# A change to a kernel

A Trainium2 kernel in raw Bass for eight cores. Each change is traced through the code before it is run; then its result is given, and at the end why.

## The inputs

From the reference program:

~~~python
kernel_name = 'mk_macaron_d1_jaxref_r4_f9b17d'
~~~

The reference program's inputs, by name, type and shape, before any split over the cores:

~~~text
L0_attn_x: float32 [4, 512, 512]
L0_attn_Wq: float32 [2048, 512]
L0_attn_Wk: float32 [2048, 512]
L0_attn_Wv: float32 [2048, 512]
L0_attn_Wa: float32 [2048, 512]
L0_attn_ba: float32 [2048]
L0_attn_Wb: float32 [16, 512]
L0_attn_bb: float32 [16]
L0_attn_qconv_w: float32 [2048, 4]
L0_attn_qconv_b: float32 [2048]
L0_attn_kconv_w: float32 [2048, 4]
L0_attn_kconv_b: float32 [2048]
L0_attn_vconv_w: float32 [2048, 4]
L0_attn_vconv_b: float32 [2048]
L0_attn_Wg: float32 [2048, 512]
L0_attn_Wo: float32 [512, 2048]
L0_attn_ln_w: float32 [128]
L0_attn_ln_b: float32 [128]
L0_ffn_lut: float32 [16]
L0_ffn_gate_idx: int32 [1376, 512]
L0_ffn_up_idx: int32 [1376, 512]
L0_ffn_down_idx: int32 [512, 1376]
~~~

## The kernel

This version passes the check below. Parts that the changes do not touch are left out, as marked.

~~~python
from contextlib import ExitStack
import concourse.bass as bass
from concourse import mybir
F32 = mybir.dt.float32
F32R = mybir.dt.float32r
BF16 = mybir.dt.bfloat16
I32 = mybir.dt.int32
U8 = mybir.dt.uint8
U16 = mybir.dt.uint16
ALU = mybir.AluOpType
ACT = mybir.ActivationFunctionType
CORES = 8
P = 128
B, T, HID = 4, 512, 512
H, D, K = 16, 128, 4
N = H
INTER, LUT = 1376, 16
# ... lines 18 to 20 left out
TT = T // P
# ... lines 22 to 24 left out
SUP, BLK = 32, 8
NB = SUP // BLK
NSUP = T // SUP
# ... lines 28 to 33 left out
def mid(ap, axis, n):
    a = ap.unsqueeze(axis)
    shape = list(a.shape)
    shape[axis] = n
    return a.broadcast_to(shape)
def after(eng, sem, n):
    if n > 0:
        eng.wait_ge(sem, n)
class Space:
    def __init__(self, nc, ctx, tag):
        self.nc, self.ctx, self.tag = nc, ctx, tag
    def sb(self, name, shape, dt=F32):
        return self.ctx.enter_context(self.nc.sbuf_tensor(f"{self.tag}_{name}", shape, dt))
    def ps(self, name, n=1, shape=(P, 512), dt=F32):
        t = [self.ctx.enter_context(self.nc.psum_tensor(f"{self.tag}_{name}{j}", list(shape), dt)) for j in range(n)]
# ... lines 49 to 51 left out
    def sems(self, name, n):
        return [self.sem(f"{name}{j}") for j in range(n)]
def identity_step(pool, ident, sem):
    pool.memset(ident[:, :], 0.0).then_inc(sem, 1)
    pool.wait_ge(sem, 1)
    pool.affine_select(out=ident[:, :], in_=ident[:, :], compare_op=ALU.not_equal, fill=1.0, base=0,
                       pattern=[[-1, P]], channel_multiplier=1).then_inc(sem, 1)
def row_stats(dve, x, n, st, mv, ve, stats):
# ... lines 60 to 65 left out
    dve.tensor_scalar(ve[:, :], mv[:, :, 1], EPS, None, ALU.add).then_inc(stats, 1)
# ... lines 67 to 73 left out
ACT_CAND = 3
def quantised_ffn(nc, xt, ident, x, lut, idx_d, gu_d, wd_d, W, w, w_in):
    with ExitStack() as ctx:
# ... lines 77 to 102 left out
        idx_in = s_.sems("idx_in", 2)
# ... lines 104 to 113 left out
        look = s_.sem("look")
        stored = s_.sems("stored", 2)
# ... lines 116 to 121 left out
        FIRST = LUT // 2 - ACT_CAND
        STEP = FIRST + 3
# ... lines 124 to 132 left out
        def buffer_free(eng, p):
            if p >= 2:
                eng.wait_ge(stored[p % 2], 16 * (p // 2))
                if p - 2 < OT:
                    eng.wait_ge(up_done, p - 1)
                else:
                    eng.wait_ge(o_done, TT * (p - 1 - OT))
# ... lines 140 to 148 left out
        def _(sp):
# ... lines 150 to 157 left out
            for p in range(1, PIECES + 1):
# ... lines 159 to 161 left out
                sp.wait_ge(look, STEP * (q + 1))
                dst = gu_d[:, start(q):start(q) + width(q)] if q < OT else wd_d[:, start(q) - GU:start(q) - GU + width(q)]
                sp.dma_start(dst, lev[q % 2][:, 0, 0:width(q)]).then_inc(stored[q % 2], 16)
                if p == 1:
                    for h in range(2):
                        sp.dma_start(w[h][:, :, :, :], W[h]).then_inc(w_in[h], 16)
# ... lines 168 to 170 left out
        def _(pool):
            identity_step(pool, ident, consts_done)
# ... lines 173 to 179 left out
        def _(pe):
            pe.wait_ge(consts_done, 2)
            pe.wait_ge(xn_done, TT)
            for k in range(KH):
                for t in range(TT):
                    last = pe.transpose(po[k][:, t * P:(t + 1) * P], xn[:, t, k * P:(k + 1) * P], ident[:, :])
                last.then_inc(tp_done, 1)
            pe.wait_ge(tp_free, KH)
            for o in range(OT):
                m = rows(o)
                pe.wait_ge(look, STEP * (o + 1))
# ... lines 191 to 195 left out
            for p in range(OT, PIECES):
                pe.wait_ge(look, STEP * (p + 1))
# ... lines 198 to 207 left out
        def _(act):
# ... lines 209 to 215 left out
                for i, (scale, by) in enumerate(DROP):
                    shifted(upper[i][:, 0:w], idx[u][:, 0:w], scale, by).then_inc(upper_done, 1)
            def spread_bits(p, i):
                if p == 0:
                    act.wait_ge(tp_free, KH)
                if i:
                    after(act, look, STEP * p)
                    if p > OT:
                        act.wait_ge(h_done, OT)
                else:
                    after(act, look, STEP * (p - (1 if p > OT else 2)) + FIRST + 2)
                act.wait_ge(upper_done, 2 * p + i + 1)
                shifted(bits_of(p, i), upper[i][:, 0:width(p)], BYTE, -BASE * BYTE).then_inc(mask_done, 1)
# ... lines 229 to 235 stand in the diff
                        act.activation(words[:, h::2], m0[u][:, 0:w], ACT.Identity, bias=half_of[:, j, 0, h:h + 1],
                                       scale=less[:, j, h:h + 1]).then_inc(cand_done, 1)
            def silu(o):
                m = rows(o)
                act.wait_ge(gate_done, o + 1)
                after(act, h_done, o)
                act.activation(sil[0:m, :], pg[0:m, :], ACT.Silu).then_inc(sil_done, 1)
            act.wait_ge(consts_done, 3 + len(SHIFTS))
            act.wait_ge(tab_done, 3)
            for p in range(PIECES):
                drop_bits(p)
                if 0 < p <= OT:
                    spread_bits(p, 0)
# ... lines 249 to 251 left out
                if p == 0:
                    for k in range(KH):
                        act.wait_ge(tp_done, k + 1)
                        act.activation(xnT[:, k, :], po[k][:, :], ACT.Copy).then_inc(tp_free, 1)
                if p == 0 or p > OT:
                    spread_bits(p, 0)
                spread_bits(p, 1)
        @block.vector
        def _(dve):
            def bit0(p):
                u, w = p % 2, width(p)
                dve.wait_ge(idx_in[u], 16 * (p // 2 + 1))
                if p >= 2:
                    dve.wait_ge(look, STEP * (p - 2) + FIRST)
                    dve.wait_ge(cand_done, 2 * ACT_CAND * (p - 1))
                dve.tensor_scalar(m0[u][:, 0:w], idx[u][:, 0:w], 31, 31, ALU.logical_shift_left, ALU.arith_shift_right)\
                   .then_inc(bit_done, 1)
# ... lines 269 to 277 stand in the diff
                u, w = p % 2, width(p)
                n = STEP * p + FIRST
                dve.wait_ge(cand_done, 2 * ACT_CAND * (p + 1))
                for bit in (3, 2, 1):
                    c = 1 << (bit - 1)
                    dve.wait_ge(mask_done, 2 * p + (2 if bit == 1 else 1))
                    dve.wait_ge(look, n)
                    dve.copy_predicated(lev[u][:, 0:c, 0:w], mid(mask_of(p, bit), 1, c), lev[u][:, c:2 * c, 0:w]).then_inc(look, 1)
                    n += 1
            def hidden(o):
                m = rows(o)
                dve.wait_ge(sil_done, o + 1)
                dve.wait_ge(up_done, o + 1)
# ... lines 291 to 312 left out
            for t in range(TT):
                dve.wait_ge(o_done, TT * (WP - 1) + t + 1)
                dve.scalar_tensor_tensor(xt[:, t, :], po[t][:, :], 0.5, xt[:, t, :], ALU.mult, ALU.add).then_inc(y_done, 1)
MATS = "kvqag"
BACK = K // 2 * 2
def projections(nc, xt, ident, w, w_in, x1, live, k_d, v_d, a_d, q_d, g_d, b_d, gk_d, gq_d, W, cw_d, ba, Wb, bb):
    with ExitStack() as ctx:
# ... lines 320 to 331 left out
        be = s_.sb("be", [H, 2, T])
# ... lines 333 to 353 left out
        out = s_.sems("out", 2)
# ... lines 355 to 365 left out
        def cols(m):
            return {"q": (T - TL - BACK, T), "g": (T - TL, T)}.get(m, (0, T))
# ... lines 368 to 430 left out
        def _(pe):
            pe.wait_ge(xn_done, TT)
            for k in range(KH):
                after(pe, tp_free, k - 1)
                for t in range(TT):
                    last = pe.transpose(tp[k % 2][:, t * P:(t + 1) * P], xn[:, t, k * P:(k + 1) * P], ident[:, :])
# ... lines 437 to 458 left out
            for n, (h, m) in enumerate(UNITS):
# ... lines 460 to 472 left out
                if n == 0:
                    pe.wait_ge(b_done, 2)
                    for f in range(FT):
                        last = pe.transpose(tp[1][:, f * N:(f + 1) * N], be[:, 1, f * P:(f + 1) * P], ident[0:H, 0:H])
# ... lines 477 to 483 left out
        def _(act):
            def load_w(h):
                after(act, wl_done, M * (h - 1))
                act.dma_start(w[h % 2][:, :, :, :], W[h]).then_inc(w_in[h % 2], 16)
            def split_w(n):
# ... lines 489 to 491 left out
                act.activation(wh[h % 2][:, i, :, :], w[h % 2][:, i, :, :], ACT.Copy).then_inc(wh_done, 1)
            for n in range(M):
                split_w(n)
            for k in range(KH):
                act.wait_ge(tp_done, k + 1)
                act.activation(xh[:, k, :], tp[k % 2][:, :], ACT.Copy).then_inc(xh_done, 1)
                act.activation(xnT[:, k, :], tp[k % 2][:, :], ACT.Copy).then_inc(tp_free, 1)
# ... lines 499 to 504 left out
            for n, (h, m) in enumerate(UNITS):
# ... lines 506 to 526 left out
                if m == "a":
                    act.wait_ge(silu_done, conv_no(M * h) + 1)
                    after(act, gram_mm, h - 1)
                    act.activation(kc[h % 2][:, :].rearrange("p (c t) -> p c t", t=SUP), res_of(h, "k"), ACT.Copy).then_inc(kc_done, 1)
                if n == 0:
                    act.wait_ge(nbT_mm, 1)
                    act.activation(nbT[:, :, :].rearrange("p f n -> p (f n)"), tp[1][:, 0:FT * N], ACT.Copy).then_inc(nbT_done, 1)
# ... lines 534 to 536 left out
        def _(dve):
# ... lines 538 to 548 left out
            dve.tensor_scalar(be[:, 1, :], be[:, 0, :], -1.0 / D, None, ALU.mult).then_inc(b_done, 1)
# ... lines 550 to 561 left out
            def blocks_of(h):
                dve.wait_ge(gram_cut, 2 * h + 2)
                for out, chunks in ((gk[:, 0:FT - QT + 1, h, :], gm[:, 0:FT - QT + 1, :]), (gk[:, FT - 1:, h, :], gm[:, FT:FT + 1, :]),
                                    (gq[:, :, h, :], gm[:, FT - 1::QT, :])):
                    ins = dve.tensor_reduce(out, chunks.rearrange("p f (b t) -> p f t b", t=BLK), mybir.AxisListType.X, ALU.add)
                ins.then_inc(gram_done, 1)
            for n, (h, m) in enumerate(UNITS):
# ... lines 569 to 580 left out
                for j in range(1, K):
                    if j > 1:
                        dve.wait_ge(taps, (K - 2) * c + j - 1)
                    ins = dve.scalar_tensor_tensor(yt[:, j:wdt], p[:, 0:wdt - j], cw[:, h, i, K - 1 - j:K - j], yt[:, j:wdt],
                                                   ALU.mult, ALU.add)
# ... lines 586 to 593 left out
def scan(nc, k_d, v_d, a_d, q_d, b_d, gk_d, gq_d, o, al_d):
    with ExitStack() as ctx:
        s_ = Space(nc, ctx, "sc")
        GR = 2
        HG = N // GR
        HEADS = [slice(g * HG, (g + 1) * HG) for g in range(GR)]
        TILE = P // SUP
        TG = HG // TILE
        CB = HG * BLK
        two = lambda name, shape: [s_.sb(f"{name}{u}", shape) for u in range(2)]
# ... lines 604 to 607 left out
        Dp = s_.sb("Dp", [P, NB, N, BLK, BLK + 1])
# ... lines 609 to 616 left out
        Gq = two("Gq", [P, NB, BLK, N, BLK])
# ... lines 618 to 620 left out
        zt = two("zt", [P, 2, HG, SUP])
        W = two("W", [P, NB - 1, HG, BLK])
        WF = two("WF", [P, HG, SUP])
        wS = two("wS", [CB, D])
        wF = two("wF", [P, TG, D])
        X = [s_.sb(f"X{g}", [CB, NB - 1, 2, HG * (SUP - BLK)]) for g in range(GR)]
        kx = s_.sb("kx", [P, NB, N, BLK])
        XF = [s_.sb(f"XF{g}", [P, TG, 2, TILE * SUP]) for g in range(GR)]
        kS = two("kS", [P, GR * TG, D])
        S = two("S", [P, HG, D])
        aT = s_.sb("aT", [N, D])
        Ab = s_.sb("Ab", [P, N, D])
        ident = s_.sb("ident", [P, P])
        busy = s_.sb("busy", [P, 512], BF16)
        mask = s_.sb("mask", [CB, HG])
        mask_t = s_.sb("mask_t", [P, TILE])
        pU = s_.ps("pU")
        pZ = s_.ps("pZ", GR)
        pC = s_.ps("pC", GR)
        pX = s_.ps("pX")
        pT = s_.ps("pT")
        pW = s_.ps("pW")
        sem, sems = s_.sem, s_.sems
        consts, cleared, busy_set, dec_set = (sem(x) for x in ("consts", "cleared", "busy_set", "dec_set"))
        CONSTS = 8
        KN_SET, D0_SET, SUF_SET, S_SET = (2, 10), 5, 6, 8
        in_done, v_in, gq_in = sems("in_done", 2), sems("v_in", 2), sems("gq_in", 2)
        g_in = sem("g_in")
        kb_done, r_done, dp_step, de_done = (sem(x) for x in ("kb_done", "r_done", "dp_step", "de_done"))
        f_done, n_step = sem("f_done"), sem("n_step")
        x_mm, x_out, kx_done = (sem(x) for x in ("x_mm", "x_out", "kx_done"))
# ... lines 652 to 658 stand in the diff
        block = ctx.enter_context(nc.Block())
        def is_q(c):
            return c >= QSUP
        def nq(c):
            return max(0, c - QSUP)
        def loads(c):
            return 16 * sum(4 if is_q(i) else 3 for i in range(c % 2, c + 1, 2))
# ... lines 666 to 671 stand in the diff
        XALL = XS + GR
        ROWS, SUMS = TILE, 2
        WFS = 2
        LAST = NSUP - 1
        al_no = lambda c: GR + (2 * GR + 1) * c
        kt_no = lambda c, g: g if c == 0 else al_no(c - 1) + 1 + g
        wf_no = lambda c, g: al_no(c) + 1 + GR + g
        def x_no(c, p):
            return p if c == 0 else XS + XALL * (c - 1) + p + min(p // 2, GR)
        def xf_no(c, g):
            return x_no(c + 1, 2 * g + 1) + 1
        def pc(g, c, j):
            c, rem = (c, SUP - (j + 1) * BLK) if j < NB - 1 else (c + 1, SUP)
            w = (1 + is_q(c)) * HG * rem
            return pC[g][:, 0:w].rearrange("p (i n t) -> p i n t", i=1 + is_q(c), n=HG)
        def incoming(g, c, j):
            return pc(g, c, j - 1) if j else pc(g, c - 1, NB - 1)
        def solved(g, c, j):
            return incoming(g, c, j)[:, 0, :, 0:BLK]
        def u_bank(g, b):
            return pZ[g] if b else pU
# ... lines 693 to 700 stand in the diff
        def keys(eng, c):
            u = c % 2
            eng.wait_ge(in_done[u], loads(c))
            if c >= 2:
                eng.wait_ge(x_mm, x_no(c - 2, XS - 1) + 1)
                if c >= 3:
                    eng.wait_ge(x_mm, xf_no(c - 3, GR - 1) + 1)
                for g in range(GR):
                    after(eng, z_mm[g], c - 2)
            eng.tensor_tensor(kbq[u][:, 0, :, :], k[u][:, :, :], b[u][:, 1, :, :], ALU.mult).then_inc(kb_done, 1)
        def decays(eng, c):
            u = c % 2
            if c >= 2:
                for g in range(GR):
                    eng.wait_ge(wf_done[g], WFS * (c - 1))
                    eng.wait_ge(zf[g], NB * (c - 1))
                    if is_q(c - 2):
                        eng.wait_ge(os_done[g], NB * nq(c - 1))
                eng.wait_ge(t_mm, al_no(c - 2) + 1)
# ... lines 720 to 726 stand in the diff
                av = blocks(a[u][:, :, :])[:, :, :, s - 1:s]
                after(eng, dp_step, n if s < BLK else 0)
                dst = Dp[:, :, :, s - 2, s:] if s > 1 else D0[u][:, :, :, 1:]
                eng.tensor_tensor(dst, Dp[:, :, :, s - 1, s:], av.broadcast_to([P, NB, N, BLK + 1 - s]), ALU.mult).then_inc(dp_step, 1)
                n += 1
            for j in range(NB - 1, -1, -1):
                eng.wait_ge(dp_step, n)
                eng.tensor_tensor(suf[u][:, j, :], suf[u][:, j + 1, :], D0[u][:, j, :, BLK], ALU.mult).then_inc(dp_step, 1)
                n += 1
        def solve_rows(eng, c):
            u = c % 2
            eng.wait_ge(g_in, 16 * NB * (c + 1))
            eng.wait_ge(dp_step, DP * (c + 1))
            if c >= 2:
                for g in range(GR):
                    eng.wait_ge(chain[g], CHAIN * (c - 1))
            n = 12 * c
            dec = Dp[:, :, :, :, :].rearrange("p j n s t -> p (j n) s t")
            gram = Gr[:, :, :, :, :].rearrange("p t j n s -> p t (j n) s")
            for h in range(2):
                kn = KN[u][:, h, :, :, :, :].rearrange("p j n t s -> p (j n) t s")
                for t in range(1, HB):
                    at = HB * h + t
                    eng.tensor_tensor(kn[:, :, t, 0:t], gram[:, at - 1, :, HB * h:at], dec[:, :, HB * h:at, at], ALU.mult).then_inc(n_step, 1)
# ... lines 751 to 754 left out
            eng.wait_ge(n_step, n + 6)
            eng.tensor_tensor(pq[:, :, 0:2], f[:, :, 9:15:5], f[:, :, 4:10:5], ALU.mult).then_inc(n_step, 1)
            eng.tensor_tensor(pq[:, :, 2:3], f[:, :, 14:15], f[:, :, 8:9], ALU.mult).then_inc(n_step, 1)
            eng.wait_ge(n_step, n + 8)
            eng.tensor_tensor(f[:, :, 8:14:5], f[:, :, 8:14:5], pq[:, :, 0:2], ALU.add).then_inc(n_step, 1)
            eng.tensor_tensor(f[:, :, 12:13], f[:, :, 12:13], pq[:, :, 2:3], ALU.add).then_inc(n_step, 1)
            eng.wait_ge(n_step, n + 10)
            eng.tensor_tensor(pq[:, :, 2:3], f[:, :, 13:14], f[:, :, 4:5], ALU.mult).then_inc(n_step, 1)
            eng.wait_ge(n_step, n + 11)
            eng.tensor_tensor(f[:, :, 12:13], f[:, :, 12:13], pq[:, :, 2:3], ALU.add).then_inc(n_step, 1)
        @block.sync
        def _(sp):
            def load(c):
                u = c % 2
                if c >= 2:
# ... lines 770 to 773 left out
                    sp.wait_ge(x_mm, xf_no(c - 2, GR - 1) + 1)
                    sp.wait_ge(t_mm, kt_no(c - 2, GR - 1) + 1)
                    if is_q(c - 2):
                        for g in range(GR):
# ... lines 778 to 781 left out
                if is_q(c):
                    sp.dma_start(kbq[u][:, 1, :, :], q_d[:, c - QSUP]).then_inc(in_done[u], 16)
            def load_grams(c):
                after(sp, f_done, c)
                after(sp, n_step, 12 * (c - 1) + 6)
                for j in range(NB):
                    src = gk_d[c:c + 1, j, 1:].rearrange("c t n s -> c t (n s)").broadcast_to([P, BLK - 1, N * BLK])
                    sp.dma_start(Gr[:, :, j, :, :].rearrange("p t n s -> p t (n s)"), src).then_inc(g_in, 16)
            def load_values(c):
                u = c % 2
                if c >= 2:
                    for g in range(GR):
                        sp.wait_ge(chain[g], CHAIN * (c - 1))
                    after(sp, om_done, BLK * nq(c - 1))
                sp.dma_start(r[u][:, :, :], v_d[:, c]).then_inc(v_in[u], 16)
            def load_queries(c):
                u = c % 2
                after(sp, o_step, BLK * nq(c - 1))
                sp.dma_start(Gq[u][:, :, :, :, :], gq_d[c - QSUP:c - QSUP + 1].broadcast_to([P, NB, BLK, N, BLK])).then_inc(gq_in[u], 16)
            load(0)
            load_values(0)
            load_grams(0)
# ... lines 804 to 816 stand in the diff
                    sp.dma_start(Ab[:, :, :], al_d[c:c + 1].broadcast_to([P, N, D])).then_inc(al_ld, 16)
                if c < LAST and is_q(c + 1):
                    load_queries(c + 1)
        @block.gpsimd
        def _(pool):
            identity_step(pool, ident, consts)
            pool.memset(mask[:, :], 1.0).then_inc(consts, 1)
            pool.wait_ge(consts, 3)
            pool.affine_select(out=mask[:, :], in_=mask[:, :], compare_op=ALU.is_ge, fill=0.0, base=0,
                               pattern=[[-BLK, HG]], channel_multiplier=1).then_inc(consts, 1)
            pool.wait_ge(consts, 4)
            pool.affine_select(out=mask[:, :], in_=mask[:, :], compare_op=ALU.is_ge, fill=0.0, base=BLK - 1,
                               pattern=[[BLK, HG]], channel_multiplier=-1).then_inc(consts, 1)
            pool.memset(mask_t[:, :], 1.0).then_inc(consts, 1)
            pool.wait_ge(consts, 6)
            pool.affine_select(out=mask_t[:, :], in_=mask_t[:, :], compare_op=ALU.is_ge, fill=0.0, base=0,
                               pattern=[[-SUP, TILE]], channel_multiplier=1).then_inc(consts, 1)
            pool.wait_ge(consts, 7)
            pool.affine_select(out=mask_t[:, :], in_=mask_t[:, :], compare_op=ALU.is_ge, fill=0.0, base=SUP - 1,
                               pattern=[[SUP, TILE]], channel_multiplier=-1).then_inc(consts, 1)
# ... lines 837 to 840 left out
                pool.memset(KN[u][:, :, :, :, :, :].rearrange("p h j n t s -> p (h j n) (t s)")[:, :, ::HB + 1], 1.0).then_inc(cleared, 1)
            clear_kn(0, 1)
            pool.memset(z0[:, :, :], 0.0).then_inc(cleared, 1)
            for u in range(2):
                pool.memset(D0[u][:, :, :, 0:1], 1.0).then_inc(cleared, 1)
            pool.memset(suf[1][:, :, :], 1.0).then_inc(cleared, 1)
            for u in range(2):
                pool.memset(S[u][:, :, :], 0.0).then_inc(cleared, 1)
            clear_kn(1, 9)
            def values(c):
                u = c % 2
                pool.wait_ge(v_in[u], 16 * (c // 2 + 1))
                pool.tensor_tensor(r[u][:, :, :], r[u][:, :, :], b[u][:, 0, :, :], ALU.mult).then_inc(r_done, 1)
# ... lines 854 to 865 stand in the diff
                    for s in range(BLK):
                        f = Gq[u][:, lo:hi, s, :, s:]
                        e = blocks(r[u][:, :, :])[:, lo:hi, :, s:s + 1]
                        ins = pool.tensor_tensor(f, f, e.broadcast_to([P, hi - lo, N, BLK - s]), ALU.mult)
                        if hi == NB:
                            ins.then_inc(om_done, 1)
            def state_decay(c, g):
                if c == 0:
                    pool.wait_ge(cleared, S_SET)
                pool.wait_ge(al_ld, 16 * (c + 1))
                pool.wait_ge(z_mm[g], c + 1)
                after(pool, s_sum[g], SUMS * c)
                pool.tensor_tensor(S[g][:, :, :], S[g][:, :, :], Ab[:, HEADS[g], :], ALU.mult).then_inc(s_dec[g], 1)
            pool.wait_ge(in_done[0], loads(0))
            values(0)
            pool.wait_ge(kb_done, 1)
            keys(pool, 1)
            for c in range(NSUP):
                if c and is_q(c - 1):
                    o_mult(c - 1)
                if c < LAST:
                    if c == 0:
                        pool.wait_ge(cleared, SUF_SET)
                    decays(pool, c + 1)
                    values(c + 1)
                    if c == 0:
                        pool.wait_ge(cleared, KN_SET[1])
                    solve_rows(pool, c + 1)
                if c < LAST - 1:
                    state_decay(c, 0)
                    state_decay(c, 1)
                if c < LAST and is_q(c + 1):
                    q_pairs(c + 1)
                if c + 2 < NSUP:
                    keys(pool, c + 2)
            o_mult(LAST)
        @block.tensor
        def _(pe):
            def turn(no, srcs):
                after(pe, t_out, no)
                for i, src in enumerate(srcs):
                    rows_ = src.shape[1]
                    last = pe.transpose(pT[0:rows_, i * D:(i + 1) * D], src, ident[:, :])
                last.then_inc(t_mm, 1)
            def tiles(t, first):
                return [t[:, first + TILE * i:first + TILE * (i + 1), :].rearrange("p n t -> p (n t)") for i in range(TG)]
# ... lines 912 to 917 left out
            def cross(c, j, g):
# ... lines 919 to 923 left out
                after(pe, x_out, x_no(c, GR * j + g))
                for i in range(1 + is_q(c)):
                    last = pe.matmul(pX[0:CB, i * HG * rem:(i + 1) * HG * rem], kx[:, j, HEADS[g], :].rearrange("p n t -> p (n t)"),
                                     kbq[u][:, i, HEADS[g], (j + 1) * BLK:], start=True, stop=True)
                last.then_inc(x_mm, 1)
            def cross_super(c, g):
                Q = 1 + is_q(c + 1)
                after(pe, x_out, xf_no(c, g))
                for t in range(TG):
                    hs = slice(g * HG + t * TILE, g * HG + (t + 1) * TILE)
                    for i in range(Q):
                        at = (t * Q + i) * P
                        last = pe.matmul(pX[:, at:at + P], k[c % 2][:, hs, :].rearrange("p n t -> p (n t)"),
                                         kbq[(c + 1) % 2][:, i, hs, :], start=True, stop=True)
                last.then_inc(x_mm, 1)
            def z_start(c, g):
                u = c % 2
                pe.wait_ge(kb_done, c + 1)
                pe.wait_ge(in_done[u], loads(c))
                if c == 1:
                    pe.wait_ge(cleared, S_SET)
                for i in range(GR):
                    after(pe, s_sum[i], SUMS * (c - 1))
                if c >= 2:
                    pe.wait_ge(zf[g], NB * (c - 1))
                for n in range(HG):
# ... lines 950 to 981 stand in the diff
                    pe.wait_ge(u_mm[g], ROWS * c + i - 1)
                elif i:
                    pe.wait_ge(zf[g], NB * (c + 1))
                elif g:
                    pe.wait_ge(s_sum[0], SUMS * c + 1)
                else:
                    after(pe, s_sum[1], SUMS * c - 1)
                at, half = slice(SUP * i, SUP * (i + 1)), u_bank(g, i % 2)[:, i // 2 * TG * D:]
                for t in range(TG):
                    last = pe.matmul(half[:, t * D:(t + 1) * D], kS[c % 2][at, g * TG + t, :], wF[g][at, t, :], start=True, stop=True)
                last.then_inc(u_mm[g], 1)
            def stay_busy(n):
                for _ in range(n):
                    pe.matmul(pW[:, :], busy[:, 0:P], busy[:, :], start=True, stop=True)
            pe.wait_ge(consts, CONSTS)
            pe.wait_ge(busy_set, 1)
            stay_busy(FILL_START)
            for g in range(GR):
                k_tiles(0, g)
            for p in range(XS):
                cross(0, p // GR, p % GR)
                stay_busy(FILL_CROSS)
            for c in range(NSUP):
                more = c < LAST
                for p in range(XALL if more else XS):
# ... lines 1007 to 1012 stand in the diff
                        cross(c + 1, j, g)
                    if j < NB - 1:
                        correct(c, g, j)
# ... lines 1016 to 1026 stand in the diff
        @block.scalar
        def _(act):
            def ends(c):
                u = c % 2
                act.wait_ge(dp_step, DP * c + BLK)
                for g in range(GR):
                    after(act, wf_done[g], WFS * (c - 1))
                act.activation(DE[u][:, :, :, :], Dp[:, :, :, :, BLK], ACT.Copy).then_inc(de_done, 1)
            def turn(no, dst, n=TG, lanes=P):
                act.wait_ge(t_mm, no + 1)
                act.activation(dst, pT[0:lanes, 0:n * D], ACT.Copy).then_inc(t_out, 1)
            def copy_k(c, g):
                after(act, u_mm[g], ROWS * (c - 1))
                turn(kt_no(c, g), kS[c % 2][:, g * TG:(g + 1) * TG, :].rearrange("p t d -> p (t d)"))
# ... lines 1041 to 1043 left out
            def order_k(c):
# ... lines 1045 to 1047 left out
                act.activation(kx[:, :, :, :], blocks(k[c % 2][:, :, :]), ACT.Copy).then_inc(kx_done, 1)
            def masked(dst, src, mask_, ins_of):
                for n in range(mask_.shape[1]):
                    ins = act.activation(dst[..., n, :], src[..., n, :], ACT.Copy, scale=mask_[:, n:n + 1])
                ins.then_inc(ins_of, 1)
            def x_mask(c, j, g):
                Q, rem = 1 + is_q(c), SUP - (j + 1) * BLK
                w = Q * HG * rem
                act.wait_ge(x_mm, x_no(c, GR * j + g) + 1)
                after(act, c_mm[g], NB * (c - 1) + j + 1)
                split = lambda ap: ap.rearrange("p (i n t) -> p i n t", i=Q, n=HG)
                masked(split(X[g][:, j, :, :].rearrange("p i x -> p (i x)")[:, 0:w]), split(pX[0:CB, 0:w]), mask, x_out)
            def xf_mask(c, g):
                Q = 1 + is_q(c + 1)
                act.wait_ge(x_mm, xf_no(c, g) + 1)
                after(act, c_mm[g], NB * c)
                masked(XF[g][:, :, 0:Q, :].rearrange("p t i (n s) -> p t i n s", n=TILE),
                       pX[:, 0:TG * Q * P].rearrange("p (t i n s) -> p t i n s", t=TG, i=Q, n=TILE), mask_t, x_out)
            act.wait_ge(consts, CONSTS)
            order_k(0)
            for g in range(GR):
                copy_k(0, g)
            ends(0)
            for p in range(XS):
                x_mask(0, p // GR, p % GR)
            for c in range(NSUP):
                more = c < LAST
                if more:
                    order_k(c + 1)
                for p in range(XALL if more else XS):
                    j, g = p // GR, p % GR
# ... lines 1079 to 1085 stand in the diff
                    if j < NB - 1 and more:
                        x_mask(c + 1, j, g)
                    if p == 0 and more:
                        copy_decays(c)
                    if more and p in (4, 5):
                        copy_k(c + 1, p - 4)
                    if more and p in (1, 3):
                        xf_mask(c, p // 2)
                    if more and p == XS:
                        ends(c + 1)
        @block.vector
        def _(dve):
            def at(c, j):
                return CHAIN * c + CH * j
            def begin(c, g, j):
                u, n, Q = c % 2, at(c, j), is_q(c)
                rb, rp = r[u][:, HEADS[g], j * BLK:(j + 1) * BLK], solved(g, c, j)
                if j == 0 and g == 0:
                    dve.wait_ge(dp_step, DP * (c + 1))
# ... lines 1105 to 1115 stand in the diff
                dve.wait_ge(chain[g], n + 1)
                dve.tensor_tensor(rp, rb, rp, ALU.add).then_inc(chain[g], 1)
                if Q:
                    dve.tensor_tensor(o[:, nq(c), HEADS[g], j * BLK:(j + 1) * BLK], zc[:, 1, :, 0:BLK], D0[u][:, j, HEADS[g], 1:],
                                      ALU.mult).then_inc(os_done[g], 1)
            def mult(c, g, j, i):
                u, n = c % 2, at(c, j) + 2 + (0, 2, 5)[i]
                f = KF[u][:, j, HEADS[g]] if i == 1 else KN[u][:, i // 2, j, HEADS[g]]
                x = solved(g, c, j)[:, :, HB * (i // 2):HB * (i // 2) + HB]
                if j == 0 and i == 0:
                    dve.wait_ge(f_done, c + 1)
                    dve.wait_ge(n_step, 12 * (c + 1))
                dve.wait_ge(chain[g], n)
                dve.tensor_tensor(tmp[g][:, :, :, :], f, mid(x, 2, HB), ALU.mult).then_inc(chain[g], 1)
            def total(c, g, j, i):
# ... lines 1131 to 1133 left out
                dve.wait_ge(chain[g], n)
                dve.tensor_reduce(dst, tmp[g][:, :, :, :], mybir.AxisListType.X, ALU.add).then_inc(chain[g], 1)
            def lower(c, g, j):
                x = solved(g, c, j)[:, :, HB:]
                dve.wait_ge(chain[g], at(c, j) + 6)
                dve.tensor_tensor(x, red[g][:, :, :], x, ALU.add).then_inc(chain[g], 1)
            def finish(c, g, j):
# ... lines 1141 to 1144 left out
                dve.wait_ge(chain[g], at(c, j + 1))
                if is_q(c):
                    dve.tensor_copy(r[u][:, HEADS[g], j * BLK:(j + 1) * BLK], src).then_inc(r_out[g], 1)
                if j == NB - 1 and c == LAST:
                    return
                if j < NB - 1:
                    after(dve, w_mm[g], (NB - 1) * (c - 1) + j + 1)
                    after(dve, wf_done[g], WFS * c)
                    dve.tensor_tensor(W[g][:, j, :, :], dec, src, ALU.mult).then_inc(w_done[g], 1)
                else:
                    dve.tensor_tensor(WF[g][:, :, j * BLK:], dec, src, ALU.mult).then_inc(wf_done[g], 1)
            def carry(c, g, j):
                Q = is_q(c)
                rem = SUP - (j + 1) * BLK
                A = mid(mid(D0[c % 2][:, j, HEADS[g], BLK], 2, rem), 1, 1 + Q)
                zn = zt[g][:, 0:1 + Q, :, (j + 1) * BLK:]
                if c or j:
                    dve.tensor_tensor(zn, A, incoming(g, c, j)[:, :, :, BLK:], ALU.mult).then_inc(zf[g], 1)
                else:
                    dve.memset(zn, 0.0).then_inc(zf[g], 1)
            def carry_super(c, g):
# ... lines 1166 to 1172 stand in the diff
                after(dve, t_mm, wf_no(c - 1, g) + 1 if c else 0)
                dst = WF[g][:, :, 0:SUP - BLK].rearrange("p n (j s) -> p j n s", s=BLK)
                dve.tensor_tensor(dst, W[g][:, :, :, :], mid(suf[c % 2][:, 1:NB, HEADS[g]], 3, BLK), ALU.mult).then_inc(wf_done[g], 1)
            def o_add(c, s):
                u = c % 2
                ov = blocks(o[:, nq(c), :, :])[:, :, :, s:]
                if s == 0:
                    for g in range(GR):
                        dve.wait_ge(os_done[g], NB * nq(c + 1))
                dve.wait_ge(om_done, BLK * nq(c) + s + 1)
                after(dve, o_step, BLK * nq(c) + s)
                dve.tensor_tensor(ov, ov, Gq[u][:, :, s, :, s:], ALU.add).then_inc(o_step, 1)
            def add_update(c, g, b):
# ... lines 1186 to 1188 left out
                new = u_bank(g, b)[:, :].rearrange("p (k t d) -> p k t d", k=2, d=D)
                dve.tensor_tensor(part, new, part, ALU.add).then_inc(s_sum[g], 1)
            dve.memset(Dp[:, :, :, :, :].rearrange("p j n s t -> p (j n) (s t)")[:, :, 1::BLK + 2], 1.0).then_inc(dec_set, 1)
# ... lines 1192 to 1199 left out
            def spare(c):
# ... lines 1201 to 1204 left out
                more = c < LAST
                if 0 <= c - 1 < LAST - 1:
# ... lines 1207 to 1214 left out
                for i in range(BLK):
                    put(c > 0 and is_q(c - 1), (1 + i // 4, "second", 1 + i % 4), o_add, c - 1, i)
                return w
            for c in range(NSUP):
                more = c < LAST
                work = spare(c)
                def between(*key):
                    for fn, args in work.get(key, ()):
# ... lines 1223 to 1253 left out
            for s in range(BLK):
                o_add(LAST, s)
def out_ffn(nc, o, g_d, x1, out, Wo, lnw_d, lnb_d, gu_d, wd_d):
    with ExitStack() as ctx:
# ... lines 1258 to 1281 left out
        ident = s_.sb("ident", [P, P])
# ... lines 1283 to 1315 left out
        def _(pool):
            identity_step(pool, ident, consts_done)
            pool.memset(half[:, :], -0.5).then_inc(consts_done, 1)
            pool.memset(avg[:, :], 1.0 / D).then_inc(consts_done, 1)
# ... lines 1320 to 1329 left out
        def _(pe):
            def stay_busy(n, bank):
                for _ in range(n):
                    pe.matmul(bank[:, :], busy[:, 0:P], busy[:, :], start=True, stop=True)
# ... lines 1334 to 1343 left out
            def spread(c):
                pe.wait_ge(r_done, 1 + c // (C // 2))
                after(pe, n_done, c - 1)
                for i in range(COLS):
                    at = c * COLS + i
                    last = pe.matmul(pv[c % 2][:, i * P:(i + 1) * P], rs[:, at:at + 1].broadcast_to([P, P]), ident[:, :],
# ... lines 1350 to 1352 left out
            stay_busy(FILL0, po[1])
            for c in range(C + 1):
                if c < C:
                    mean(c)
                    stay_busy(FILL1, po[1])
                if c:
                    var(c - 1)
                    stay_busy(FILL1, po[1])
# ... lines 1361 to 1369 left out
            stay_busy(FILL2, pv[0])
            pe.wait_ge(xn_done, TO)
            for k in range(KH):
                after(pe, tp_free, k - 1)
                for t in range(TO):
                    last = pe.transpose((pt, pr)[k % 2][:, t * P:(t + 1) * P], xn[:, t, k * P:(k + 1) * P], ident[:, :])
# ... lines 1376 to 1394 left out
        def _(act):
# ... lines 1396 to 1407 left out
            for k in range(KH):
                act.wait_ge(tp_done, k + 1)
                act.activation(xnT[:, k, :], (pt, pr)[k % 2][:, 0:TL], ACT.Copy).then_inc(tp_free, 1)
# ... lines 1411 to 1416 left out
        def _(dve):
# ... lines 1418 to 1428 left out
            for c in range(C):
                centre(c)
                if c % (C // 2) == C // 2 - 1:
                    dve.wait_ge(v_done, c + 1)
                    h = slice((c + 1 - C // 2) * COLS, (c + 1) * COLS)
                    dve.tensor_scalar(ve[:, h], pr[:, h], EPS * D, None, ALU.add).then_inc(e_done, 1)
# ... lines 1435 to 1441 left out
            for t in range(TO):
                dve.wait_ge(p_done, t + 1)
                dve.tensor_tensor(x[:, t, :], x[:, t, :], po[t][:, :], ALU.add).then_inc(x2_done, 1)
# ... lines 1445 to 1449 left out
                dve.tensor_scalar(va[:, t:t + 1], mv[:, t, 1:2], EPS, None, ALU.add).then_inc(stats, 1)
# ... lines 1451 to 1458 left out
            for t in range(TO):
                dve.wait_ge(o_done, t + 1)
                dve.scalar_tensor_tensor(x[:, t, :], po[t][:, :], 0.5, x[:, t, :], ALU.mult, ALU.add).then_inc(y_done, 1)
def program(nc, t):
    def scratch(name, shape):
        return nc.dram_tensor(name, tuple(shape), F32, kind="Internal").ap()
# ... lines 1465 to 1467 left out
    b_d, al_d = scratch("b_d", [NSUP, 2, N, SUP]), scratch("al_d", [NSUP, N, D])
    gk_d, gq_d = scratch("gk_d", [NSUP, NB, BLK, N, BLK]), scratch("gq_d", [NSUP - QSUP, NB, BLK, N, BLK])
    with ExitStack() as ctx:
        s_ = Space(nc, ctx, "ab")
        xt, ident = s_.sb("xt", [P, TT, HID]), s_.sb("ident", [P, P])
        w, w_in = [s_.sb(f"w{j}", [P, len(MATS), KH, P]) for j in range(2)], s_.sems("w_in", 2)
        quantised_ffn(nc, xt, ident, t["x"], t["lut"], t["idx"], gu_d, wd_d, t["W"], w, w_in)
        projections(nc, xt, ident, w, w_in, x1, t["live"], k_d, v_d, a_d, q_d, g_d, b_d, gk_d, gq_d,
                    t["W"], t["conv"], t["ba"], t["Wb"], t["bb"])
# ... lines 1477 to 1479 left out
def kernel(**inputs):
# ... lines 1481 to 1488 left out
    per_head = lambda W: W.reshape(H, D, KH, P).transpose(0, 3, 2, 1)
    conv = np.stack([np.concatenate([g[n + "conv_w"], g[n + "conv_b"][:, None]], axis=1).reshape(H, D, K + 1) for n in "kvq"], axis=2)
    shared = {
        "lut": g["lut"], "idx": np.concatenate(pieces, axis=1),
        "W": np.stack([per_head(g["W" + m]) for m in MATS], axis=2),
        "conv": conv.transpose(1, 0, 2, 3), "ba": g["ba"].reshape(H, D).T, "Wb": g["Wb"].T, "bb": g["bb"],
        "Wo": g["Wo"].T.reshape(H, D, HID).transpose(1, 0, 2), "ln_w": g["ln_w"], "ln_b": g["ln_b"],
# ... lines 1496 to 1505 left out
    t = {k[3:]: nc.dram_tensor(k, v.shape, mybir.dt.from_np(v.dtype), kind="ExternalInput").ap() for k, v in maps[0].items()}
# ... lines 1507 to 1510 left out
~~~

## The check

Each version is built for the chip and then run in the instruction-level simulator with its race detector on. The run must end, and the outputs must be finite and agree with the reference within bounds. A version can fail by a data race, a semaphore race, a deadlock, NaN or inf, wrong values, a read of memory that it has not written, or a refusal by the build. The simulator fills memory that was never written with NaN and refuses most reads of bytes that still belong to an earlier tile.

## Change 1, to the kernel above

~~~diff
--- before.py
+++ after.py
@@ -229,7 +229,7 @@
             def candidates(p):
                 u, w = p % 2, width(p)
                 act.wait_ge(bit_done, p + 1)
-                buffer_free(act, p)
+                after(act, look, STEP * (p - 1))
                 for j in range(FIRST, LUT // 2):
                     words = lev[u][:, j, 0:w].bitcast(U16)
                     for h in range(2):
@@ -269,9 +269,10 @@
             def first_levels(p):
                 u, w = p % 2, width(p)
                 after(dve, look, STEP * p)
-                buffer_free(dve, p)
                 dve.wait_ge(bit_done, p + 1)
-                for j in range(FIRST):
+                for j in range(FIRST - 1, -1, -1):
+                    if j == 0:
+                        buffer_free(dve, p)
                     dve.tensor_scalar(lev[u][:, j, 0:w].bitcast(I32), m0[u][:, 0:w], lutx[:, j:j + 1],
                                       lut_sb[:, 2 * j:2 * j + 1].bitcast(I32), ALU.bitwise_and, ALU.bitwise_xor).then_inc(look, 1)
             def select(p):
@@ -652,7 +653,7 @@
         t_mm, t_out, al_st, al_ld = (sem(x) for x in ("t_mm", "t_out", "al_st", "al_ld"))
         dq_done = sem("dq_done")
         z_mm, w_mm, w_out, c_mm, u_mm = (sems(x, GR) for x in ("z_mm", "w_mm", "w_out", "c_mm", "u_mm"))
-        chain, w_done, wf_done, zf, z_add = (sems(x, GR) for x in ("chain", "w_done", "wf_done", "zf", "z_add"))
+        chain, w_done, wf_done, zf = (sems(x, GR) for x in ("chain", "w_done", "wf_done", "zf"))
         r_out = sems("r_out", GR)
         s_dec, s_sum, os_done = (sems(x, GR) for x in ("s_dec", "s_sum", "os_done"))
         om_done, o_step = sem("om_done"), sem("o_step")
@@ -666,6 +667,7 @@
         def blocks(ap):
             return ap.rearrange("p n (j t) -> p j n t", j=NB)
         CH = 9
+        PAIRS = BLK - 1
         CHAIN = NB * CH
         DP = BLK + NB
         XS = GR * (NB - 1)
@@ -693,8 +695,9 @@
         def zbank(g):
             return pZ[g][:, :].rearrange("p (i n t) -> p i n t", i=2, t=SUP)
         FILL_START, FILL_CROSS = 8, 3
-        FILLS, FILLQ = (4, 4, 4, 4, 4, 4, 2, 8), (3, 3, 3, 3, 3, 3, 2, 6)
-        UPDATES = {6: [(0, i) for i in range(TILE)], 0: [(1, i) for i in range(TILE)]}
+        FILLS, FILLQ = (4, 0, 6, 0, 5, 4, 2, 5), (3, 0, 5, 0, 4, 4, 2, 5)
+        FILL_CROSSED, FILL_TURN, FILL_UPDATES = {1: 4, 3: 2}, 1, 1
+        UPDATES = {6: [(0, i) for i in range(TILE)], 7: [(1, i) for i in range(TILE)]}
         def updates(c, p):
             of = c if p >= XS else c - 1
             return [(of, i, r_) for i, r_ in UPDATES.get(p, ()) if 0 <= of < LAST - 1]
@@ -720,7 +723,7 @@
             after(eng, de_done, c)
             after(eng, f_done, c)
             after(eng, n_step, 12 * (c - 1) + 6)
-            after(eng, dq_done, BLK * nq(c))
+            after(eng, dq_done, PAIRS * nq(c))
             eng.wait_ge(in_done[u], loads(c))
             n = DP * c
             for s in range(BLK, 0, -1):
@@ -804,13 +807,11 @@
             for c in range(NSUP):
                 if c < LAST:
                     load(c + 1)
+                    load_grams(c + 1)
                     load_values(c + 1)
                 if c < LAST - 1:
                     sp.wait_ge(t_out, al_no(c) + 1)
                     sp.dma_start(al_d[c], aT[:, :]).then_inc(al_st, 16)
-                if c < LAST:
-                    load_grams(c + 1)
-                if c < LAST - 1:
                     sp.wait_ge(al_st, 16 * (c + 1))
                     for g in range(GR):
                         after(sp, s_dec[g], c)
@@ -854,12 +855,13 @@
             def q_pairs(c):
                 u = c % 2
                 pool.wait_ge(gq_in[u], 16 * (nq(c) // 2 + 1))
-                for s in range(BLK):
-                    f = Gq[u][:, :, s, :, s:]
-                    pool.tensor_tensor(f, f, Dp[:, :, :, s, s + 1:], ALU.mult).then_inc(dq_done, 1)
+                for s in range(PAIRS):
+                    f = Gq[u][:, :, s, :, s + 1:]
+                    pool.tensor_tensor(f, f, Dp[:, :, :, s, s + 2:], ALU.mult).then_inc(dq_done, 1)
             def o_mult(c):
                 u = c % 2
-                pool.wait_ge(dq_done, BLK * nq(c + 1))
+                pool.wait_ge(dq_done, PAIRS * nq(c + 1))
+                pool.wait_ge(gq_in[u], 16 * (nq(c) // 2 + 1))
                 for lo, hi in ((0, NB),) if c < LAST else ((0, NB - 1), (NB - 1, NB)):
                     for g in range(GR):
                         pool.wait_ge(r_out[g], NB * nq(c) + hi)
@@ -950,32 +952,34 @@
                     last = pe.matmul(zbank(g)[:, 0:1 + is_q(c), n, :], S[g][:, n, :],
                                      kbq[u][:, 0:1 + is_q(c), g * HG + n, :], start=True, stop=True)
                 last.then_inc(z_mm[g], 1)
-            def turn_w(c, g, j):
-                n = NB * c + j
-                pe.wait_ge(w_done[g], (NB - 1) * c + j + 1)
-                pe.wait_ge(zf[g], n + 1)
+            def keep_z(c, g, j):
+                pe.wait_ge(zf[g], NB * c + j + 1)
                 if is_q(c):
                     pe.wait_ge(os_done[g], NB * nq(c) + j + 1)
                     pe.wait_ge(r_out[g], NB * nq(c) + j + 1)
-                pe.transpose(pC[g][0:CB, 0:D], W[g][:, j, :, :].rearrange("p n t -> p (n t)"), ident[:, :]).then_inc(w_mm[g], 1)
+                new = pc(g, c, j)
+                pe.matmul(new, ident[:, :], zt[g][:, 0:new.shape[1], :, SUP - new.shape[3]:], start=True, stop=False)
+            def turn_w(c, g, j):
+                pe.wait_ge(w_done[g], (NB - 1) * c + j + 1)
+                after(pe, w_out[g], (NB - 1) * c + j)
+                pe.transpose(pW[0:CB, 0:D], W[g][:, j, :, :].rearrange("p n t -> p (n t)"), ident[:, :]).then_inc(w_mm[g], 1)
             def correct(c, g, j):
                 pe.wait_ge(x_out, x_no(c, GR * j + g) + 1)
                 pe.wait_ge(w_out[g], (NB - 1) * c + j + 1)
                 w = (1 + is_q(c)) * HG * (SUP - (j + 1) * BLK)
                 pe.matmul(pC[g][:, 0:w], wS[g][:, :], X[g][:, j, :, :].rearrange("p i x -> p (i x)")[:, 0:w],
-                          start=True, stop=True).then_inc(c_mm[g], 1)
+                          start=False, stop=True).then_inc(c_mm[g], 1)
             def correct_super(c, g):
                 Q = 1 + is_q(c + 1)
                 pe.wait_ge(wf_done[g], WFS * (c + 1))
                 turn(wf_no(c, g), tiles(WF[g], 0))
-                if is_q(c):
-                    pe.wait_ge(os_done[g], NB * nq(c + 1))
-                    pe.wait_ge(r_out[g], NB * nq(c + 1))
+                keep_z(c, g, NB - 1)
+                stay_busy(FILL_TURN)
                 pe.wait_ge(x_out, xf_no(c, g) + 1)
                 pe.wait_ge(t_out, wf_no(c, g) + 1)
                 for t in range(TG):
                     last = pe.matmul(pc(g, c, NB - 1)[:, :, t * TILE:(t + 1) * TILE, :], wF[g][:, t, :], XF[g][:, t, 0:Q, :],
-                                     start=True, stop=True)
+                                     start=False, stop=(t == TG - 1))
                 last.then_inc(c_mm[g], 1)
             def update(c, g, i):
                 if i >= 2:
@@ -1007,6 +1011,7 @@
                     j, g = p // GR, p % GR
                     if j < NB - 1:
                         turn_w(c, g, j)
+                        keep_z(c, g, j)
                     else:
                         correct_super(c, g)
                     if j < NB - 1 and more:
@@ -1016,11 +1021,14 @@
                     if p == 0 and more:
                         decay_rows(c)
                     for u in updates(c, p):
+                        if u[2] % 2 == 0:
+                            stay_busy(FILL_UPDATES)
                         update(*u)
                     if more and p in (3, 5):
                         z_start(c + 1, p // 4)
                     if more and p in (4, 5):
                         k_tiles(c + 1, p - 4)
+                    stay_busy(FILL_CROSSED.get(p, 0))
                     if more and p in (1, 3):
                         cross_super(c, p // 2)
                     stay_busy((FILLQ if is_q(c) else FILLS)[p])
@@ -1079,7 +1087,7 @@
                     if j < NB - 1:
                         act.wait_ge(w_mm[g], (NB - 1) * c + j + 1)
                         after(act, c_mm[g], NB * c + j)
-                        act.activation(wS[g][:, :], pC[g][0:CB, 0:D], ACT.Copy).then_inc(w_out[g], 1)
+                        act.activation(wS[g][:, :], pW[0:CB, 0:D], ACT.Copy).then_inc(w_out[g], 1)
                     else:
                         after(act, u_mm[g], ROWS * c)
                         turn(wf_no(c, g), wF[g][:, :, :].rearrange("p t d -> p (t d)"))
@@ -1105,11 +1113,7 @@
                     dve.wait_ge(r_done, c + 1)
                 src, zc = z0[:, :, :], incoming(g, c, j)
                 if c or j:
-                    m = NB * c + j
-                    dve.wait_ge(c_mm[g], m)
-                    dve.wait_ge(zf[g], m)
-                    dve.tensor_tensor(zc, zt[g][:, 0:1 + Q, :, j * BLK:], zc, ALU.add).then_inc(z_add[g], 1)
-                    dve.wait_ge(z_add[g], m)
+                    dve.wait_ge(c_mm[g], NB * c + j)
                     src = rp
                 after(dve, chain[g], n)
                 dve.tensor_tensor(rp, src, D0[u][:, j, HEADS[g], 0:BLK], ALU.mult).then_inc(chain[g], 1)
@@ -1166,7 +1170,7 @@
                 Q = is_q(c + 1)
                 A = mid(mid(suf[c % 2][:, 0, HEADS[g]], 2, SUP), 1, 1 + Q)
                 dve.wait_ge(z_mm[g], c + 1)
-                dve.wait_ge(z_add[g], NB * c + NB - 1)
+                dve.wait_ge(c_mm[g], NB * c + NB - 1)
                 dve.tensor_tensor(zt[g][:, 0:1 + Q, :, :], zbank(g)[:, 0:1 + Q], A, ALU.mult).then_inc(zf[g], 1)
             def to_end(c, g):
                 dve.wait_ge(w_done[g], (NB - 1) * (c + 1))
~~~

### Trace

1. Hunks in order.
 - `candidates`: ACT waits `look` at `STEP*(p-1)` in place of `buffer_free`; touches `lev[u][:, 5:8]`.
 - `first_levels`: j runs 4..0, with `buffer_free` only before j = 0.
 - `z_add` is dropped; `PAIRS` = 7 is added.
 - Fill tables change, and group 1's updates move from p = 0 of the next super to p = 7.
 - `decays` waits `PAIRS*nq(c)`.
 - `load_grams(c+1)` moves ahead of `load_values(c+1)`.
 - `q_pairs` skips the diagonal; `o_mult` also waits `gq_in`.
 - `keep_z` is new on PE (`zt` into `pC[g]`); `turn_w` goes to `pW`; `correct` and `correct_super` accumulate.
 - The PE loop gains `keep_z` and fills; ACT reads `pW`.
 - `begin` loses its add; `carry_super` waits `c_mm`.

2. `lev` in the first phase. STEP = 8, FIRST = 5. Candidates j = 5..7 are read by `select(p-2)` at bit 3, c = 4 (`lev[u][:, c:2*c]`). That piece's last `look` is 8(p-1). For p = 2 the wait is 8, all of piece 0. Closed for these slots. Slots 1..4 are read only by `select`; DVE waits `look >= STEP*p`. The store reads `lev[q % 2][:, 0, ...]`, and `buffer_free` precedes the write of slot 0. The PE readers of `lev` are left out; its guards `up_done`/`o_done` sit in `buffer_free`, matching the decoded level at slot 0. `select(p)` still starts at `STEP*p + FIRST`, so all five writes are complete whatever their order.

3. Could ACT have depended on `buffer_free` elsewhere? `spread_bits` has its own waits, on `look`, `h_done` and `upper_done`. `bits_of` is left out, so nothing further is claimed.

4. Shapes of `keep_z`. NB = 4, HG = 8. For j = 0, 1, 2, rem = 24, 16, 8; with queries w = 384, 256, 128. For j = 3, `pc` moves to c+1 with rem = 32, w = 512 at most: one bank. `zt[..., SUP - new.shape[3]:]` starts at 8, 16, 24 and 0. The removed add used `zt[..., j*BLK:]` at the following `begin`: 8, 16, 24, 0. These agree. Both operands are F32 in SBUF, over 128 partitions.

5. Does accumulation hold? `keep_z` with `start=True` clears the bank's bits and sets those of its w columns; `correct` with `start=False` covers exactly 0:w, so it adds. `correct_super` has TG = 2 slices, both `start=False`, each over columns `keep_z` wrote. Only the last has `stop=True`; the Trainium skill's PSUM page says `last_mm` acts like no flag, so on the chip slice 0 is complete too. Nothing else writes `pC[g]` between them: `cross` goes to `pX`, fills to `pW`.

6. `keep_z` is K = 128 and `correct` is K = 64 (CB = 64) into one bank. Is this a row-tile conflict? The forbidden case is two different row tiles of one tiling mode. These overlap in rows 0..63 and are different modes, and the Trainium skill's TensorE page has matmuls start and end in program order. That order also makes `c_mm`, on `correct`, cover `keep_z`'s reads of `zt`.

7. Who still reads `pC[g]` when `keep_z` writes? For j < 3, `turn_w` waited `w_done` (the last read by W); `keep_z` waits `zf` (`carry`), `os_done` and `r_out`. For j = 3, `wf_done >= 2(c+1)` covers WF, and `zf >= 4c+4` covers `carry_super`. No DVE access is left uncovered.

8. Writes of `zt`. `carry(c,g,j)` follows `begin`, which waits `c_mm >= 4c+j`, so `keep_z` of j-1 has ended. `carry_super` waits 4c+3, `correct(c,g,2)`. Its former wait was `z_add` 4c+3, incremented only by `begin(c,g,3)`, so in DVE order it comes after that `begin` and the new wait is already met. At c = 0, j = 0 `carry` memsets `zt[..., 8:]`, exactly what `keep_z(0,g,0)` reads. The removed `zf` wait in `begin` is covered because `keep_z` waited the same value.

9. `pW` is shared with `stay_busy`. Can a fill overwrite the transpose before ACT copies it? For j < 3 the order is `turn_w`, `keep_z`, `cross`, `correct`; `correct` waits `w_out[g] >= 3c+j+1`. No fill stands before that wait. The other group's next `turn_w` is behind the same wait. `FILL_TURN` is in `correct_super`, when no transpose is pending in `pW`. ACT and PE do not meet in this bank.

10. Updates of group 1. At p = 7, XS = 6 gives `of = c`, so each c < LAST-1 is still done once. Operand `wF[1]` is ready: `correct_super(c,1)` waited `t_out`. i = 0 waits `s_sum[0] >= 2c+1`, protecting `pU`; i = 1 waits `zf[1] >= 4c+4`, protecting `pZ[1]`; i = 2, 3 wait for the earlier row tile.

11. Can that `s_sum` wait deadlock? PE now stops at p = 7 of c before `turn_w(c+1,0,0)`. The adds of c run in DVE super c+1, from `spare(c+1)`; their slots are left out. DVE can pass j = 0 of c+1 for both groups: it needs `c_mm[g] >= 4(c+1)`, given by p = 6 and 7 before the updates. Only j = 1 needs new PE work. The add also needs `s_dec` for c, from Pool iteration c after `solve_rows(c+1)`, whose `chain >= CHAIN*c` is super c-1. `al_ld` for c needs `decay_rows(c)`, p = 0. None needs PE of c+1. A cycle would arise only with the first add of group 0 placed in j >= 1; printed `o_add` slots begin at key 1 and the add slots cannot be read. This remains a risk, not a finding.

12. `load_grams(c+1)` waits `f_done >= c+1` and `n_step >= 12c+6`, both from `solve_rows(c)`. That runs in Pool iteration c-1 and needs grams and values of c, issued in SP iteration c-1. `state_decay(c-2)` ahead of it needs `al_ld` from SP iteration c-2. No loop. Gr is protected by the same waits.

13. `q_pairs`. The memset `[:, :, 1::BLK + 2]` over rows of 9 gives flat 1, 11, 21: `Dp[s][s+1] = 1.0`. `decays` writes row s-2 from column s, so never that entry. The skipped factor is 1. For s = 0 both operands have 7 columns; for s = 6 both have 1. Counts are 7 per super in both waits. The diagonal now comes straight from DMA, and `o_mult` waits `gq_in` itself; the next load in that slot waits for `o_step` after that use.

14. Fill tuples have 8 entries for p = 0..7, and `u[2]` is the row index of `(of, i, r_)`. Both are sound.

15. Weighing. No fault is shown. The riskiest new access is the fill's and transpose's shared use of `pW`, closed by `pe.wait_ge(w_out[g], (NB - 1) * c + j + 1)`; the residual risk is the unseen slot of `add_update`. The forecast is that the version passes.

Verdict before the run: it passes the check (chance of passing: 80 in 100).

### Result

The version failed with a semaphore race.

~~~text
SemaphoreRace: Pool (I-4461) increments semaphore 176:sc_n_step from 12 to 13 and is not ordered after DVE (I-10517)'s wait for it >= 8, which can be met by DVE (I-10514) (incremented it to 7), DVE (I-10515) (incremented it to 8) and also by DVE (I-10514) (incremented it to 7) and this update: on hardware the wait may pass after either.
~~~

## Trying a fix

The message sets Pool's update of `n_step` from 12 to 13, the first of `solve_rows(pool, 1)`, against DVE's wait for 8, which is `pe`-free code of `solve_rows` at c = 0, likely called in left-out DVE lines. Pool's start is guarded only by `g_in`, `dp_step` and, in `decays`, `f_done >= 1` and `n_step >= 6`. Before, `load_grams(1)` followed `sp.wait_ge(t_out, al_no(c) + 1)`; that transpose follows `turn_w(0,0,0)` and so DVE's finished solve. Moving `load_grams(c + 1)` ahead removed this: six counts now release grams 1, hence Pool, while DVE still needs 8, 10 and 11. Pool's count could replace DVE's eighth. The repair must order Pool after count 12. A wait in `solve_rows` does so and leaves the early gram load in place; moving the load back would undo it.

~~~diff
--- before.py
+++ after.py
@@ -745,4 +745,5 @@
                     eng.wait_ge(chain[g], CHAIN * (c - 1))
             n = 12 * c
+            after(eng, n_step, n)
             dec = Dp[:, :, :, :, :].rearrange("p j n s t -> p (j n) s t")
             gram = Gr[:, :, :, :, :].rearrange("p t j n s -> p t (j n) s")
~~~

Count 12 comes from DVE's last solve instruction, issued after its waits for 6, 8, 10 and 11, so every Pool update follows them. It also follows the twelve counts that `mult` waits for. Later supers wait only for Pool's own earlier counts. DVE's solve of super 0 needs nothing from Pool's solve of super 1, so no cycle arises. The remaining risk is a second fault hidden by this one, chiefly the unseen `add_update` slots against the updates moved to p = 7. Chance of passing: 80 in 100.

The patched version passed the check.

The pass confirms that Pool's start lacked order after count 12; the patched version was not run on a chip. The patch cures this and gives up only overlap of Pool's first solve with DVE's last steps. "guarded only by" is false: `de_done`, `in_done`, `v_in` and `cleared` are awaited too. "`pe`-free code" means nothing here. "only for Pool's own earlier counts" omits DVE's twelve. The call that makes DVE solve super 0 stands in lines left out, as does part of `solve_rows`; that DVE solves super 0 is read from the message, which names DVE's counts 7 and 8 and its wait for 8. Other hunks remain unproven singly.

## Why change 1 failed

An increment that a wait did not count, and that could stand in for one it counted, is safe only when ordered after the wait or after the increments it counted. Formerly ACT's turn behind `t_out` >= 3 followed `w_mm`, `w_done` and DVE's `mult`. The change let `load_grams(1)`, and with it Pool, start after six counts. On a chip, an early pass of the wait for 11 could let DVE read `pq` unfinished, since the Trainium skill (VectorE) warns that a read right after the same engine's write is unsafe without a semaphore; yet Pool first awaits a grams DMA, whose fixed cost alone is roughly 2 µs, so harm is unclear.

The trace in hindsight. Step 12 went wrong. It quoted the right numbers, "`f_done >= c+1` and `n_step >= 12c+6`", and then asked only whether a loop or a `Gr` overwrite could arise. It also said `solve_rows(c)` "runs in Pool iteration c-1", which has no meaning for c = 0: the Pool loop prints only `solve_rows(pool, c + 1)`, so super 0 is not solved there. `mult(0, ...)` nevertheless waits for 12 counts.

The step did not ask what the old place behind `t_out` had ordered. Listing Pool's `n_step` waits before its first increment of that semaphore would have shown none above 6.

Step 6 rested the row-tile question on overlapping rows, on "different modes" and on program order. The Trainium skill (PSUM) reports the collision for row tiles of one tiling mode, so "different modes" alone takes this pair out of that case; this did not decide the result.

To carry over. When a load is moved ahead of a wait, list what that wait ordered transitively, and where two engines increment one semaphore, check that the second engine's first increment comes after the first engine's last wait for its own counts, or after the counts which that wait needs.
